# Thirteen residual stages: mixture-of-experts FFNs and four kinds of attention

A Trainium2 kernel in raw Bass, and a series of changes to it. Each change is traced through the code, then its result is given.

The kernel keeps the residual `X` for 2048 tokens in SBUF and runs the thirteen entries of `STAGES` over it: routed or plain feed-forward layers and four attention variants. Every engine has its own program that walks the same `stages` list, and each stage record holds how far the shared semaphores (`w_ready`, `x_done`, `xt_lo` and others) had been counted before that stage. SP loads weight pieces into the four `RAW` slots, Pool splits most of them into high and low float32r parts, PE multiplies into eight PSUM banks, and ACT and DVE do the activations, masks and most of the residual adds. Semaphores alone order the engines. In `attn2` a loop over the eight batches projects queries, keys and values, runs 32 heads through masked softmax, and adds the output projection to `X`, with small tables loaded by DMAs that count on `c_in`.

## The inputs

The reference program's inputs, by name, type and shape:

~~~text
L0_attn_hidden_states: float32 [8, 256, 256]
L0_attn_Wq: float32 [2048, 256]
L0_attn_Wk: float32 [2048, 256]
L0_attn_Wv: float32 [4096, 256]
L0_attn_Wo: float32 [256, 4096]
L0_attn_Wq_conv: float32 [2048, 128, 4]
L0_attn_bq_conv: float32 [2048]
L0_attn_Wk_conv: float32 [2048, 128, 4]
L0_attn_bk_conv: float32 [2048]
L0_attn_Wg: float32 [16, 256]
L0_attn_bg: float32 [16]
L0_attn_Wb: float32 [16, 256]
L0_attn_bb: float32 [16]
L0_ffn_gate_w: float32 [256, 7]
L0_ffn_expert_bias: float32 [7]
L0_ffn_shared_w1: float32 [1, 256, 256]
L0_ffn_shared_w2: float32 [1, 128, 256]
L0_ffn_routed_w1: float32 [7, 256, 256]
L0_ffn_routed_w2: float32 [7, 128, 256]
L1_attn_w_qkv: float32 [768, 256]
L1_attn_w_swiglu: float32 [2048, 256]
L1_attn_w_out: float32 [256, 1024]
L1_ffn_gate_w: float32 [8, 256]
L1_ffn_w1: float32 [8, 176, 256]
L1_ffn_w2: float32 [8, 176, 256]
L1_ffn_w3: float32 [8, 256, 176]
L1_ffn_sw1: float32 [352, 256]
L1_ffn_sw2: float32 [352, 256]
L1_ffn_sw3: float32 [256, 352]
L2_attn_wq: float32 [256, 256]
L2_attn_bq: float32 [256]
L2_attn_wk: float32 [256, 256]
L2_attn_bk: float32 [256]
L2_attn_wv: float32 [256, 256]
L2_attn_bv: float32 [256]
L2_attn_wo: float32 [256, 256]
L2_attn_bo: float32 [256]
L2_ffn_Wsh_up: float32 [2, 256, 128]
L2_ffn_Wsh_down: float32 [2, 128, 256]
L2_ffn_Wrt_up: float32 [16, 256, 128]
L2_ffn_Wrt_down: float32 [16, 128, 256]
L2_ffn_W_router: float32 [256, 16]
L3_attn_Wq: float32 [16, 256]
L3_attn_Wk: float32 [16, 256]
L3_attn_Wog: float32 [256, 256]
L3_attn_Wig: float32 [256, 256]
L3_attn_g_weight: float32 [256]
L3_ffn_W_router: float32 [8, 256]
L3_ffn_W_sgate: float32 [1, 256]
L3_ffn_Ws_gate_up: float32 [256, 1408]
L3_ffn_Ws_down: float32 [704, 256]
L3_ffn_We_gate_up: float32 [8, 256, 352]
L3_ffn_We_down: float32 [8, 176, 256]
~~~

## The kernel

This version passes the check below. Parts that the changes do not touch are left out, as marked.

~~~python
import concourse.bass as bass
from concourse import mybir
from contextlib import ExitStack
from types import SimpleNamespace as NS
F32 = mybir.dt.float32
F32R = mybir.dt.float32r
BF16 = mybir.dt.bfloat16
I32 = mybir.dt.int32
ACT = mybir.ActivationFunctionType
ALU = mybir.AluOpType
AX = mybir.AxisListType
P = 128
B, S, D = 8, 256, 256
T = B * S
NT = T // P
KC = D // P
W = 512
NW = T // W
LN_EPS = 1e-5
L0_E, L0_F = 7, 128
L0_CAP = max(1, T // L0_E)
SHIFTS = (26, 22, 18, 14, 10, 6, 2, 0)
# ... lines 23 to 26 left out
HK, VE_W, CK = 16, 256, 4
VC = VE_W // P
Q_COL, K_COL = 0, KC * P
CONV_Q, CONV_K = 2 * KC * P, 2 * KC * P + CK * P
WV_COL = CONV_K + CK * P
WO_COL = WV_COL + VC * D
HEAD_COLS = WO_COL + VC * D
PIECES = 4
PIECE = HEAD_COLS // PIECES
PAIRS = HK // 2
STEPS = 2 * NW
AFT_EPS, AFT_FLOOR = 1.1920929e-07, 1e-6
NH, HD = 32, 8
HPR = 32 // HD
FAR = 1e30
GK, GC = 16, 32
NGC = S // GC
GLA_EPS = 1e-5
TRI = S + P
FFNS = {
    'L0': NS(J=L0_E + 1, comb=(1, L0_E + 1), R=L0_E, E=8, act=ACT.Silu, gated=True, scale=0.5, router=0),
    'L1': NS(J=14, comb=(0, 11), R=L1_E, E=8, act=ACT.Silu, gated=True, scale=0.5, router=1),
    'AFT': NS(J=L1_DFF // P, comb=(0, 0), R=0, E=0, act=ACT.Silu, gated=True, scale=1.0, router=None),
    'L2': NS(J=L2_E + L2_SH, comb=(0, L2_E), R=L2_E, E=16, act=ACT.Gelu, gated=False, scale=0.5, router=2),
    'L3': NS(J=17, comb=(0, 17), R=L3_E + 1, E=10, act=ACT.Silu, gated=True, scale=0.5, router=3),
}
for _f in FFNS.values():
    _f.cols = (2 if _f.gated else 1) * KC * P + D
    _f.softmax = 16 if _f.E == 16 else 8
MAXW = max(_f.J * _f.cols for _f in FFNS.values())
RAW_SLOTS, RAW_COLS = 4, 768
STAGES = ['ffn:L0','attn0','ffn:L0','ffn:L1','attn1','ffn:AFT','ffn:L1','ffn:L2','attn2','ffn:L2','ffn:L3','attn3','ffn:L3']
def build(nc, d, out):
    with ExitStack() as ctx:
        def size_of(shape, dt):
            n = 2 if dt == BF16 else 4
            for s in shape[1:]:
                n *= s
            return -(-n // 64) * 64
        class Region:
            def __init__(self, lo, hi):
                self.hi, self.at = hi, lo
            def put(self, name, shape, dt=F32):
                t = nc.alloc_sbuf_tensor_at(name, shape, dt, offset=self.at)
                self.at += size_of(shape, dt)
                assert self.at <= self.hi, (name, self.at - self.hi)
                return t
        main = Region(-(-nc.sbuf_base // 64) * 64, nc.sbuf_usable_end)
        X = main.put('X', [P, NT, D])
        XTH = main.put('XTH', [P, KC, T], F32R)
        XTL = main.put('XTL', [P, KC, T], F32R)
        RAW = main.put('RAW', [P, RAW_SLOTS, RAW_COLS])
        IDZ = main.put('IDZ', [P, S])
        TAB = main.put('TAB', [P, 2, P])
        ID, BLK, ONE = TAB[:, 0, :], TAB[0:112, 1, 0:112], TAB[0:112, 1, 112:113]
        IDB = main.put('IDB', [P, P], BF16)
        CSH = main.put('CSH', [112, len(SHIFTS)], I32)
        RWR = main.put('RWR', [P, 4, KC, 16])
        RWH = main.put('RWH', [P, 4, KC, 16], F32R)
        RWL = main.put('RWL', [P, 4, KC, 16], F32R)
        EB = main.put('EB', [P, 8])
        ST6 = main.put('ST6', [P, NT, 6])
        MV = main.put('MV', [P, NT, 2])
        VE = main.put('VE', [P, 2 * NT])
        SD = main.put('SD', [P, 2 * NT])
        RS = main.put('RS', [P, 2 * NT])
        xn0 = main.at
        XN = main.put('XN', [P, NT, D])
        a0, a1 = main.at, nc.sbuf_usable_end
        r = Region(a0, a1)
        WH = r.put('WH', [P, MAXW], F32R)
        WL = r.put('WL', [P, MAXW], F32R)
        a2 = r.at
        SEL = r.put('SEL', [112, 17 * P], BF16)
        HH = r.put('HH', [P, 2, W], F32R)
        HL = r.put('HL', [P, 2, W], F32R)
        r = Region(r.at - 2 * size_of([P, 2, W], F32), r.at)
        LX = r.put('LX', [P, NT, 16])
        LE = r.put('LE', [P, NT, 16])
        RK = r.put('RK', [P, NT, 16])
        CB = r.put('CB', [P, NT, 16])
        SM = r.put('SM', [P, 3, NT])
        C3 = r.put('C3', [P, NT, 48], BF16)
        r = Region(xn0, a0)
        GS = r.put('GS', [P, 2, W])
        HT = r.put('HT', [P, 2, W])
        HF = r.put('HF', [P, 2, W])
        CT3 = r.put('CT3', [48, T], BF16)
        CMP = Region(xn0, a0).put('CMP', [P, 16, NT, 16])
        l0w = FFNS['L0'].J * FFNS['L0'].cols * 4
        r = Region(a0 + l0w, a0 + MAXW * 4)
        SC = r.put('SC', [112, T])
        SG = r.put('SG', [112, T])
        SQ = r.put('SQ', [112, T])
        r = Region(a0 + MAXW * 4 + l0w, a2)
        CT0 = r.put('CT0', [112, 3, T], BF16)
        SCT = r.put('SCT', [8, T])
        LO, CAND, INC = (r.put(n, [112, 1], I32) for n in ('LO', 'CAND', 'INC'))
        CNT, FLG, NF = (r.put(n, [112, 1]) for n in ('CNT', 'FLG', 'NF'))
        r = Region(xn0, a0)
        DEC = r.put('DEC', [P, 2, TRI])
        PF = r.put('PF', [P, 2, TRI])
        PH = r.put('PH', [P, 2, TRI], F32R)
        PL = r.put('PL', [P, 2, TRI], F32R)
        QS = r.put('QS', [P, W])
        KS = r.put('KS', [P, W])
        r = Region(a0, a1)
        HWH = r.put('HWH', [P, 2, HEAD_COLS], F32R)
        HWL = r.put('HWL', [P, 2, HEAD_COLS], F32R)
        MH = r.put('MH', [P, KC, D], F32R)
        ML = r.put('ML', [P, KC, D], F32R)
        BB = r.put('BB', [P, 2, T])
        GB = r.put('GB', [P, 2, T])
        QPH = r.put('QPH', [P, 2, CK - 1 + S + 1], F32R)
        QPL = r.put('QPL', [P, 2, CK - 1 + S + 1], F32R)
        KPH = r.put('KPH', [P, 2, CK - 1 + S + 1], F32R)
        KPL = r.put('KPL', [P, 2, CK - 1 + S + 1], F32R)
        QG = r.put('QG', [P, W])
        QH = r.put('QH', [P, W], F32R)
        QL = r.put('QL', [P, W], F32R)
        KH = r.put('KH', [P, W], F32R)
        KL = r.put('KL', [P, W], F32R)
        v0 = r.at
        VH = r.put('VH', [P, 2, W // P, D], F32R)
        VL = r.put('VL', [P, 2, W // P, D], F32R)
        BG = Region(v0, r.at).put('BG', [2 * HK, T])
        CBIAS = r.put('CBIAS', [P, HK + 1, 2])
        HBIAS = r.put('HBIAS', [P, 2, 2])
        WBG = r.put('WBG', [P, KC, 2 * HK])
        WBGH = r.put('WBGH', [P, KC, 2 * HK], F32R)
        WBGL = r.put('WBGL', [P, KC, 2 * HK], F32R)
        BGB = r.put('BGB', [2 * HK, 1])
        r = Region(a0, a1)
        QKVH = r.put('QKVH', [P, KC, 3 * D], F32R)
        QKVL = r.put('QKVL', [P, KC, 3 * D], F32R)
        CUMR = r.put('CUMR', [P, 2, P])
        CUM = r.put('CUM', [P, 2, P], F32R)
        QKS = r.put('QKS', [P, NT, 2 * D])
        VS = r.put('VS', [P, NT, D])
        JUNK = r.put('JUNK', [P, 4, D])
        WF = r.put('WF', [P, 2, 2 * D])
        WFH = r.put('WFH', [P, 4, 2 * D], F32R)
        WFL = r.put('WFL', [P, 4, 2 * D], F32R)
        DEN = r.put('DEN', [P, D])
        NUM = r.put('NUM', [P, D])
        r = Region(a0, a1)
        AWH = r.put('AWH', [P, 4, KC * D], F32R)
        AWL = r.put('AWL', [P, 4, KC * D], F32R)
        ABIAS = r.put('ABIAS', [P, 3, KC])
        BO = r.put('BO', [P, D])
        HMASK = r.put('HMASK', [P, HPR])
        FMASK = r.put('FMASK', [P, TRI])
        QT = r.put('QT', [P, KC, S])
        KT = r.put('KT', [P, KC, S])
        VT = r.put('VT', [P, KC, S])
        QM = r.put('QM', [P, HPR, KC, S])
        VP = r.put('VP', [P, 2, NH, HD + 1])
        SX = r.put('SX', [P, 3, TRI])
        MN = r.put('MN', [P, 3, 2])
        PX = r.put('PX', [P, 3, TRI])
        PT = r.put('PT', [P, 2, TRI])
        RD = r.put('RD', [P, 2, NH])
        ON = r.put('ON', [P, 2, D])
        OTH = r.put('OTH', [P, KC, S], F32R)
        OTL = r.put('OTL', [P, KC, S], F32R)
        YO = r.put('YO', [P, 2, D])
        r = Region(a0, a1)
        GWH = r.put('GWH', [P, 10, 512], F32R)
        GWL = r.put('GWL', [P, 10, 512], F32R)
        GMASK = r.put('GMASK', [P, B])
        GG = r.put('GG', [P, D])
        TMASK = r.put('TMASK', [P, TRI])
        GQ = r.put('GQ', [P, S])
        GKS = r.put('GKS', [P, S])
        GA = r.put('GA', [P, S])
        CP = r.put('CP', [P, S])
        CI = r.put('CI', [P, S])
        QD = r.put('QD', [P, S])
        KD = r.put('KD', [P, S])
        KCH = r.put('KCH', [P, NGC, S])
        QB = r.put('QB', [P, S])
        AT = r.put('AT', [P, TRI])
        XG = r.put('XG', [P, NT, D])
        OS = r.put('OS', [P, NT, D])
        SL = r.put('SL', [P, NT, D])
        GTH = r.put('GTH', [P, KC, S], F32R)
        GTL = r.put('GTL', [P, KC, S], F32R)
        OB = r.put('OB', [P, 2, D])
        GJ = r.put('GJ', [P, D])
        bank = [ctx.enter_context(nc.psum_tensor(f'bank{i}', [P, W], F32)) for i in range(8)]
        dgates = nc.dram_tensor('dgates', [2 * HK + 1, T], F32).ap()
        dscore = nc.dram_tensor('dscore', [8, T], F32).ap()
        def sem(name):
            return ctx.enter_context(nc.semaphore(name))
# ... lines 221 to 253 left out
        s_done, s_masked, s_exp, s_turned, s_copied, s_pv = (sem(n) for n in (
            's_done', 's_masked', 's_exp', 's_turned', 's_copied', 's_pv'))
        o_rd, o_norm, o_turned, o_hi, o_lo, o_done, o_bias = (sem(n) for n in (
            'o_rd', 'o_norm', 'o_turned', 'o_hi', 'o_lo', 'o_done', 'o_bias'))
        g_in, gq_done, gq_sb, gk_sb, ga_sb, xg_done, xg_kept, kch_ready = (sem(n) for n in (
            'g_in', 'gq_done', 'gq_sb', 'gk_sb', 'ga_sb', 'xg_done', 'xg_kept', 'kch_ready'))
        gqb, gs_done, gs_masked, go_done, go_kept, go_turned, go_hi, go_lo, gg_done, gg_sum, gg_silu, gg_sd, gg_var = (sem(n) for n in (
            'gqb', 'gs_done', 'gs_masked', 'go_done', 'go_kept', 'go_turned', 'go_hi', 'go_lo', 'gg_done', 'gg_sum', 'gg_silu', 'gg_sd', 'gg_var'))
        stages = []
        c = NS(pieces=0, steps=0, prods=0, outs=0, ln=0, tr=0, route=0, l0=0, soft=0, xd=0)
        for s in STAGES:
            kind, _, name = s.partition(':')
            st = NS(kind=kind, name=name, **vars(c))
            if kind == 'ffn':
                st.f = ff = FFNS[name]
                st.ncomb = ff.comb[1] - ff.comb[0]
                c.pieces += ff.J
                c.steps += NW * ff.J
                c.prods += NW * st.ncomb * ff.gated
                c.outs += NW
                c.ln += name != 'AFT'
                c.tr += name != 'AFT'
                c.route += ff.router is not None
                c.l0 += name == 'L0'
                c.soft += name in ('L1', 'L2', 'L3')
                c.xd += NW
            if kind == 'attn0':
                c.pieces += (HK + 1) * PIECES
                c.ln += 1
                c.tr += 1
                c.xd += HK * NW
            if kind == 'attn1':
                c.pieces += KC
                c.ln += 1
                c.tr += 2
            if kind == 'attn2':
                c.pieces += 4
                c.ln += 1
                c.tr += 1
                c.xd += B
            if kind == 'attn3':
                c.pieces += 10
                c.ln += 1
                c.tr += 1
                c.xd += NT
            stages.append(st)
        total = c
        class Steps:
            n = 0
            def __call__(self, ins):
                self.n += 1
                ins.then_inc(dve_step, 1)
                nc.vector.wait_ge(dve_step, self.n)
        step = Steps()
        def f32(ap):
            return ap.bitcast(F32)
        def mm3(o, lhs, rhs, start, stop):
            (lh, ll), (rh, rl) = lhs, rhs
            nc.tensor.matmul(o, lh, rh, start=start, stop=False)
            nc.tensor.matmul(o, lh, rl, start=False, stop=False)
            return nc.tensor.matmul(o, ll, rh, start=False, stop=stop)
        def xt(k, lo, n):
            return XTH[:, k, bass.ds(lo, n)], XTL[:, k, bass.ds(lo, n)]
        RING = (6, 7, 4, 5)
        HALF = NT // 2
        def ln_vector(dve, st):
# ... lines 320 to 324 left out
            step(last)
            nc.vector.tensor_scalar(VE[:, 0:NT], MV[:, :, 1], LN_EPS, None, ALU.add).then_inc(ln_var, 1)
            dve.wait_ge(ln_sd, st.ln + 1)
            step(nc.vector.reciprocal(RS[:, 0:NT], SD[:, 0:NT]))
            for t in range(NT):
                nc.vector.tensor_scalar(XN[:, t, :], X[:, t, :], MV[:, t, 0:1], RS[:, t:t + 1],
                                        ALU.subtract, ALU.mult).then_inc(xn_ready, 1)
        def ln_scalar(act, st):
            act.wait_ge(ln_var, st.ln + 1)
            nc.scalar.activation(SD[:, 0:NT], VE[:, 0:NT], ACT.Sqrt).then_inc(ln_sd, 1)
        def turn_tensor(pe, n, src, ready, before):
            for p in range(HALF):
                pe.wait_ge(ready, before + 2 * p + 2)
                if p >= len(RING):
                    pe.wait_ge(xt_lo, n * HALF + p - len(RING) + 1)
# ... lines 340 to 345 left out
        def turn_scalar(act, n):
            for p in range(HALF):
                act.wait_ge(turned, n * HALF + p + 1)
                o = bank[RING[p % len(RING)]][:, :].rearrange('p (k t) -> p k t', k=KC)
                nc.scalar.activation(XTH[:, :, p * 2 * P:(p + 1) * 2 * P], o, ACT.Copy).then_inc(xt_hi, 1)
        def turn_vector(dve, n):
            for p in range(HALF):
                dve.wait_ge(xt_hi, n * HALF + p + 1)
                o = bank[RING[p % len(RING)]][:, :].rearrange('p (k t) -> p k t', k=KC)
                nc.vector.tensor_tensor(XTL[:, :, p * 2 * P:(p + 1) * 2 * P], o,
                                        f32(XTH[:, :, p * 2 * P:(p + 1) * 2 * P]), ALU.subtract).then_inc(xt_lo, 1)
        LG = bank[1][:, 0:NT * 16].rearrange('p (t e) -> p t e', e=16)
        def route_tensor(pe, st):
            ff = st.f
            pe.wait_ge(xt_lo, (st.tr + 1) * HALF)
            pe.wait_ge(consts, 3)
            for t in range(NT):
# ... lines 363 to 365 left out
            last.then_inc(logits, 1)
            pe.wait_ge(comb_ready, st.route + 1)
            if st.name != 'L0':
                for t in range(NT):
# ... lines 370 to 373 left out
            for half in range(2):
                if half:
                    pe.wait_ge(sct_c, 2 * st.l0 + 1)
                for t in range(8):
                    last = nc.tensor.transpose(bank[4 + t // 4][0:8, (t % 4) * P:(t % 4 + 1) * P],
                                               CB[:, 8 * half + t, 0:8], ID)
                last.then_inc(sct_t, 1)
            for n in range(len(SHIFTS)):
                pe.wait_ge(flags, len(SHIFTS) * st.l0 + n + 1)
                nc.tensor.matmul(bank[4][0:112, 0:1], BLK, FLG[:, :], start=True, stop=True).then_inc(nflags, 1)
        def route_scalar(act, st):
            ff = st.f
            act.wait_ge(soft_in, st.route + 1)
            if st.name == 'L0':
                nc.scalar.activation(LE[:, :, 0:8], LX[:, :, 0:8], ACT.Sigmoid).then_inc(soft_out, 1)
                for half in range(2):
                    act.wait_ge(sct_t, 2 * st.l0 + half + 1)
                    for q in range(2):
                        last = nc.scalar.activation(SCT[:, (2 * half + q) * W:(2 * half + q + 1) * W],
# ... lines 393 to 417 left out
        def route_vector(dve, st):
# ... lines 419 to 432 left out
            E, R = ff.softmax, ff.R
# ... lines 434 to 450 left out
        def capacity_vector(dve, st):
            dve.wait_ge(score_in, 16 * L0_E * (st.l0 + 1))
            step(nc.vector.memset(LO[:, :], 0))
            for n, shift in enumerate(SHIFTS):
                step(nc.vector.tensor_tensor(CAND[:, :], LO[:, :], CSH[:, n:n + 1], ALU.bitwise_or))
                step(nc.vector.tensor_scalar(SG[:, :], SC[:, :], f32(CAND[:, :]), None, ALU.is_ge, ALU.add,
                                             accum_out=CNT[:, :]))
                nc.vector.tensor_scalar(FLG[:, :], CNT[:, :], float(L0_CAP), None, ALU.is_ge).then_inc(flags, 1)
                dve.wait_ge(nflags, len(SHIFTS) * st.l0 + n + 1)
                step(nc.vector.tensor_scalar(NF[:, :], bank[4][0:112, 0:1], 1.0, 1.0, ALU.max, ALU.subtract))
                step(nc.vector.tensor_scalar(INC[:, :], NF[:, :], float(1 << shift), None, ALU.mult))
# ... lines 462 to 475 left out
        def ffn_tensor(pe, st):
            ff = st.f
            pe.wait_ge(xt_lo, (st.tr + (st.name != 'AFT')) * HALF)
            with pe.Fori(0, NW) as i:
                tok = nc.tensor.snap(i * W)
                before = nc.tensor.snap(i * ff.J + st.steps)
                def down(j):
                    pe.wait_ge(h_ready, before + (j + 1))
                    col = j * ff.cols + ff.cols - D
                    for u in range(W // P):
# ... lines 486 to 491 left out
                for j in range(ff.J):
                    pe.wait_ge(w_ready, st.pieces + j + 1)
                    weighted = ff.comb[0] <= j < ff.comb[1]
                    for m in range(2 if ff.gated else 1):
# ... lines 496 to 499 left out
                    if weighted:
                        if j == ff.comb[0]:
                            pe.wait_ge(comb_t, st.route + 1)
                            pe.wait_ge(sel_in, 16 * (st.route + 1))
                        if st.name == 'L0':
                            for part in range(3):
# ... lines 506 to 514 left out
        def ffn_scalar(act, st):
            ff = st.f
            with act.Fori(0, NW) as i:
                before = nc.scalar.snap(i * ff.J + st.steps)
                for j in range(ff.J):
                    act.wait_ge(up_done, before + (j + 1))
                    nc.scalar.activation(GS[:, j % 2, :], bank[j % 2][:, :], ff.act).then_inc(act_done, 1)
                    if j >= 2:
                        act.wait_ge(down_done, before + (j - 1))
                    act.wait_ge(h_done, before + (j + 1))
                    nc.scalar.activation(HH[:, j % 2, :], HF[:, j % 2, :], ACT.Copy).then_inc(hh_done, 1)
        def ffn_vector(dve, st):
            ff = st.f
            with dve.Fori(0, NW) as i:
                before = nc.vector.snap(i * ff.J + st.steps)
                prods = nc.vector.snap(i * st.ncomb + st.prods)
                for j in range(ff.J):
                    a = j % 2
                    weighted = ff.comb[0] <= j < ff.comb[1]
                    dve.wait_ge(act_done, before + (j + 1))
                    src = GS
                    if ff.gated and weighted:
                        nc.vector.tensor_tensor(HT[:, a, :], GS[:, a, :], bank[2 + a][:, :], ALU.mult).then_inc(prod_done, 1)
                        dve.wait_ge(prod_done, prods + (j - ff.comb[0] + 1))
                        src = HT
                    if weighted:
# ... lines 541 to 545 left out
                    if j >= 2:
                        dve.wait_ge(down_done, before + (j - 1))
                    dve.wait_ge(hh_done, before + (j + 1))
                    nc.vector.tensor_tensor(HL[:, a, :], HF[:, a, :], f32(HH[:, a, :]), ALU.subtract).then_inc(h_ready, 1)
                dve.wait_ge(down_done, before + ff.J)
                tile = nc.vector.snap(i * (W // P))
                for q in range(2):
                    x = X[:, bass.ds(tile + 2 * q, 2), :]
                    last = nc.vector.scalar_tensor_tensor(x, bank[6 + q][:, :].rearrange('p (t d) -> p t d', t=2),
                                                          ff.scale, x, ALU.mult, ALU.add)
                last.then_inc(x_done, 1)
        def decay0_tensor(pe, st):
            pe.wait_ge(xt_lo, (st.tr + 1) * HALF)
            pe.wait_ge(a_split, 2)
            for n in range(NW):
# ... lines 561 to 566 left out
        def attn0_tensor(pe, st):
            decay0_tensor(pe, st)
            with pe.Fori(0, PAIRS) as i:
# ... lines 570 to 572 left out
                def weights(hh, col, n=P):
                    return HWH[:, hh, col:col + n], HWL[:, hh, col:col + n]
                def scores(s):
                    pe.wait_ge(qk_ready, done * 2 + 2 * (s + 1))
                    if s:
                        pe.wait_ge(x_done, done + (st.xd + s))
                    for b in range(2):
                        t0 = b * S
# ... lines 581 to 596 left out
                for s in range(STEPS):
                    hh, n = divmod(s, NW)
                    if n == 0:
                        pe.wait_ge(w_ready, pieces + PIECES * (hh + 1))
                        if hh:
                            pe.wait_ge(v_ready, done + s)
# ... lines 603 to 641 left out
                def scores_hi(s):
                    act.wait_ge(p_done, done + (s + 1))
                    nc.scalar.activation(PH[:, :, :], PF[:, :, :], ACT.Copy).then_inc(p_hi, 1)
# ... lines 645 to 687 left out
                def weigh(s):
                    dve.wait_ge(dec_done, done + (s + 1))
                    dve.wait_ge(sc_done, done + (s + 1))
                    for b in range(2):
                        last = nc.vector.tensor_tensor(PF[:, b, :], bank[6 + b][:, 0:TRI], DEC[:, b, :], ALU.mult)
                    last.then_inc(p_done, 1)
                def scores_lo(s):
                    dve.wait_ge(p_hi, done + (s + 1))
                    nc.vector.tensor_tensor(PL[:, :, :], PF[:, :, :], f32(PH[:, :, :]), ALU.subtract).then_inc(p_ready, 1)
                def add(s):
                    tile = (s % NW) * (W // P)
                    dve.wait_ge(pv_done, done + (NW + s + 1))
                    for b in range(2):
                        x = X[:, tile + 2 * b:tile + 2 * b + 2, :]
                        last = nc.vector.tensor_tensor(x, bank[6 + b][:, :].rearrange('p (t d) -> p t d', t=2), x, ALU.add)
                    last.then_inc(x_done, 1)
# ... lines 704 to 739 left out
            def piece_lo(parity, slot, split):
                part = slice(slot * PIECE, (slot + 1) * PIECE)
                pool.wait_ge(w_hi, split)
                nc.gpsimd.tensor_tensor(HWL[:, parity, part], RAW[:, slot, 0:PIECE], f32(HWH[:, parity, part]),
                                        ALU.subtract).then_inc(w_ready, 1)
# ... lines 745 to 863 left out
            def weigh(t):
                dve.wait_ge(aft_w, t + 1)
                nc.vector.tensor_tensor(WF[:, t % 2, 0:D], WF[:, t % 2, D:2 * D], VS[:, t, :], ALU.mult).then_inc(aft_wv, 1)
            def divide(t):
                dve.wait_ge(cum_done, t + 1)
                step(nc.vector.tensor_scalar(DEN[:, :], bank[t % 4][:, D:2 * D], AFT_FLOOR, None, ALU.add))
                step(nc.vector.reciprocal(DEN[:, :], DEN[:, :]))
                step(nc.vector.tensor_tensor(NUM[:, :], DEN[:, :], bank[t % 4][:, 0:D], ALU.mult))
                nc.vector.tensor_tensor(XN[:, t, :], NUM[:, :], QKS[:, t, 0:D], ALU.mult).then_inc(y_ready, 1)
# ... lines 873 to 880 left out
        def attn1_pool(pool, st):
            for t in range(NT):
                pool.wait_ge(xn_ready, st.ln * NT + t + 1)
                nc.gpsimd.tensor_tensor(X[:, t, :], X[:, t, :], XN[:, t, :], ALU.add).then_inc(x_plus, 1)
            split_pieces(pool, st, KC, 3 * D, lambda j: QKVH[:, j, :], lambda j: QKVL[:, j, :])
# ... lines 886 to 888 left out
        def attn2_tensor(pe, st):
            pe.wait_ge(xt_lo, (st.tr + 1) * HALF)
            pe.wait_ge(w_ready, st.pieces + 4)
            pe.wait_ge(c_ones, 1)
            with pe.Fori(0, B) as i:
# ... lines 894 to 911 left out
                def scores(h):
# ... lines 913 to 917 left out
                    nc.tensor.matmul(o[:, 0:P], QM[rows, j, c, 0:P], KT[rows, c, 0:P], start=True, stop=True)
                    nc.tensor.matmul(o[:, P:TRI], QM[rows, j, c, P:S], KT[rows, c, 0:S], start=True, stop=True).then_inc(s_done, 1)
                def turn(h):
                    pe.wait_ge(s_exp, heads + (h + 1))
# ... lines 922 to 928 left out
                    last.then_inc(s_turned, 1)
                def values(h):
                    pe.wait_ge(s_copied, heads + (h + 1))
                    col = slice(h * (HD + 1), (h + 1) * (HD + 1))
                    a = h % 2
                    nc.tensor.matmul(bank[0][:, col], PT[:, a, 0:P], VP[:, 0, h, :], start=True, stop=True)
                    nc.tensor.matmul(bank[1][:, col], PT[:, a, P:S], VP[:, 0, h, :], start=True, stop=False)
                    nc.tensor.matmul(bank[1][:, col], PT[:, a, S:TRI], VP[:, 1, h, :], start=False, stop=True).then_inc(s_pv, 1)
                for n in range(NH + 3):
                    if n < NH:
# ... lines 939 to 947 left out
                last.then_inc(o_turned, 1)
                pe.wait_ge(o_lo, one)
                for t in range(2):
                    for c in range(KC):
                        part = slice(t * P, (t + 1) * P)
                        last = mm3(bank[3][:, t * D:(t + 1) * D], (OTH[:, c, part], OTL[:, c, part]),
                                   (AWH[:, 3, c * D:(c + 1) * D], AWL[:, 3, c * D:(c + 1) * D]), c == 0, c == KC - 1)
                last.then_inc(o_done, 1)
        def attn2_scalar(act, st):
            act.wait_ge(c_in, 80)
            with act.Fori(0, B) as i:
                heads = nc.scalar.snap(i * NH)
                three = nc.scalar.snap(i * 3)
                one = nc.scalar.snap(i + 1)
                for m, dst in enumerate((QT, KT, VT)):
                    act.wait_ge(proj_done, three + (m + 1))
                    for c in range(KC):
                        nc.scalar.activation(dst[:, c, :], bank[m][:, c * S:(c + 1) * S], ACT.Identity,
                                             bias=ABIAS[:, m, c:c + 1]).then_inc(qkv_sb, 1)
                for h in range(NH):
                    act.wait_ge(s_masked, heads + (h + 1))
                    if h >= 3:
                        act.wait_ge(s_turned, heads + (h - 2))
                    nc.scalar.activation(PX[:, h % 3, 0:P], SX[:, h % 3, 0:P], ACT.Exp, scale=-1.0, bias=MN[:, h % 3, 0:1])
                    nc.scalar.activation(PX[:, h % 3, P:TRI], SX[:, h % 3, P:TRI], ACT.Exp, scale=-1.0,
                                         bias=MN[:, h % 3, 1:2]).then_inc(s_exp, 1)
                act.wait_ge(o_turned, one)
                nc.scalar.activation(OTH[:, :, :], bank[2][:, :].rearrange('p (c t) -> p c t', c=KC), ACT.Copy).then_inc(o_hi, 1)
        def attn2_vector(dve, st):
            nc.vector.memset(VP[:, :, :, HD:HD + 1], 1.0).then_inc(c_ones, 1)
            nc.vector.sem_inc(o_bias, 1)
            dve.wait_ge(c_in, 80)
            with dve.Fori(0, B) as i:
                heads = nc.vector.snap(i * NH)
                six = nc.vector.snap(i * 6)
                one = nc.vector.snap(i + 1)
                two = nc.vector.snap(i * 2 + 2)
                tile = nc.vector.snap(i * 2)
                dve.wait_ge(qkv_sb, six + 2)
                for j in range(HPR):
                    last = nc.vector.tensor_scalar(QM[:, j, :, :], QT[:, :, :], HMASK[:, j:j + 1], None, ALU.mult)
                last.then_inc(qm_ready, 1)
                def mask(h):
                    for n, part in enumerate((slice(0, P), slice(P, TRI))):
                        last = nc.vector.tensor_tensor_reduce(out=SX[:, h % 3, part], in0=bank[4 + h % 3][:, part], in1=FMASK[:, part],
                                                              scale=1.0, scalar=3e38, op0=ALU.add, op1=ALU.min,
                                                              accum_out=MN[:, h % 3, n:n + 1])
                    last.then_inc(s_masked, 1)
                def copy(h):
                    if h < 0:
                        dve.wait_ge(vt_turned, one)
                        nc.vector.tensor_copy(VP[:, h + 2, :, 0:HD], bank[3][:, (h + 2) * D:(h + 3) * D]
                                              .rearrange('p (h d) -> p h d', d=HD)).then_inc(vp_ready, 1)
                        return
                    dve.wait_ge(s_turned, heads + (h + 1))
                    if h >= 2:
                        dve.wait_ge(s_pv, heads + (h - 1))
                    nc.vector.tensor_copy(PT[:, h % 2, :], bank[(7, 3)[h % 2]][:, 0:TRI]).then_inc(s_copied, 1)
                for n in range(NH + 2):
                    if n < NH:
                        dve.wait_ge(s_done, heads + (n + 1))
                        if n >= 3:
                            dve.wait_ge(s_exp, heads + (n - 2))
                    copy(n - 2)
                    if n < NH:
                        mask(n)
                dve.wait_ge(s_pv, heads + NH)
                for t in range(2):
                    o = bank[t][:, 0:NH * (HD + 1)].rearrange('p (h d) -> p h d', d=HD + 1)
                    last = nc.vector.reciprocal(RD[:, t, :], o[:, :, HD])
                last.then_inc(o_rd, 1)
                dve.wait_ge(o_rd, one)
                for t in range(2):
                    o = bank[t][:, 0:NH * (HD + 1)].rearrange('p (h d) -> p h d', d=HD + 1)
                    nc.vector.tensor_tensor(ON[:, t, :].rearrange('p (h d) -> p h d', d=HD), o[:, :, 0:HD],
                                            RD[:, t, :].unsqueeze(2).to_broadcast([P, NH, HD]), ALU.mult).then_inc(o_norm, 1)
                dve.wait_ge(o_hi, one)
                nc.vector.tensor_tensor(OTL[:, :, :], bank[2][:, :].rearrange('p (c t) -> p c t', c=KC), f32(OTH[:, :, :]),
                                        ALU.subtract).then_inc(o_lo, 1)
                dve.wait_ge(o_done, one)
                nc.vector.tensor_tensor(YO[:, :, :], bank[3][:, :].rearrange('p (t d) -> p t d', t=2),
                                        BO[:, :].unsqueeze(1).to_broadcast([P, 2, D]), ALU.add).then_inc(o_bias, 1)
                dve.wait_ge(o_bias, one + 1)
                x = X[:, bass.ds(tile, 2), :]
                nc.vector.tensor_tensor(x, x, YO[:, :, :], ALU.add).then_inc(x_done, 1)
        def attn2_sync(sp, st):
            for t, name in ((ABIAS, 'abias'), (HMASK, 'hmask'), (FMASK, 'fmask')):
                sp.dma_start(t[tuple([slice(None)] * len(t.shape))], d[name]).then_inc(c_in, 16)
            sp.dma_start(BO[:, :], d['bo'].to_broadcast([P, D])).then_inc(c_in, 16)
            sp.dma_start(YO[:, 0, :], d['bo'].to_broadcast([P, D])).then_inc(c_in, 16)
        def attn3_tensor(pe, st):
            pe.wait_ge(xt_lo, (st.tr + 1) * HALF)
            pe.wait_ge(w_ready, st.pieces + 10)
            for m in range(2):
                for b in range(B):
                    for k in range(KC):
                        n = (m * KC + k) * B + b
                        w = slice(n % 4 * P, (n % 4 + 1) * P)
                        last = mm3(bank[m][:, 0:S], (GWH[:, n // 4, w], GWL[:, n // 4, w]), xt(k, b * S, S),
                                   b == 0 and k == 0, b == B - 1 and k == KC - 1)
                last.then_inc(gq_done, 1)
            for t in range(NT):
                if t >= 4 and t % 2 == 0:
                    pe.wait_ge(xg_kept, t // 2 - 1)
                for k in range(KC):
                    last = mm3(bank[2 + t // 2 % 2][:, t % 2 * D:(t % 2 + 1) * D], xt(k, t * P, P),
                               (GWH[:, 8, k * D:(k + 1) * D], GWL[:, 8, k * D:(k + 1) * D]), k == 0, k == KC - 1)
                if t % 2:
                    last.then_inc(xg_done, 1)
            pe.wait_ge(kch_ready, 1)
            with pe.Fori(0, B) as i:
                one = nc.tensor.snap(i + 1)
                tile = nc.tensor.snap(i * 2)
                pe.wait_ge(gqb, one)
                for c in range(NGC):
                    q = QB[:, c * GC:(c + 1) * GC]
                    last = nc.tensor.matmul(bank[4][:, c * GC:(c + 1) * GC], KCH[:, c, 0:P], q, start=True, stop=True)
                    if c >= NGC // 2:
                        last = nc.tensor.matmul(bank[4][:, P + c * GC:P + (c + 1) * GC], KCH[:, c, P:S], q, start=True, stop=True)
                last.then_inc(gs_done, 1)
                pe.wait_ge(gs_masked, one)
                nc.tensor.matmul(bank[5][:, 0:D], AT[:, 0:P], XN[:, bass.ds(tile, 1), :].rearrange('p a d -> p (a d)'), start=True, stop=True)
                nc.tensor.matmul(bank[5][:, D:2 * D], AT[:, P:S], XN[:, bass.ds(tile, 1), :].rearrange('p a d -> p (a d)'), start=True, stop=False)
                nc.tensor.matmul(bank[5][:, D:2 * D], AT[:, S:TRI], XN[:, bass.ds(tile + 1, 1), :].rearrange('p a d -> p (a d)'),
                                 start=False, stop=True).then_inc(go_done, 1)
                pe.wait_ge(go_kept, one)
                for t in range(2):
                    for c in range(KC):
                        last = nc.tensor.transpose(bank[6][:, c * S + t * P:c * S + (t + 1) * P], OB[:, t, c * P:(c + 1) * P], ID)
                last.then_inc(go_turned, 1)
                pe.wait_ge(go_lo, one)
                for t in range(2):
                    for c in range(KC):
                        part = slice(t * P, (t + 1) * P)
                        last = mm3(bank[7][:, t * D:(t + 1) * D], (GTH[:, c, part], GTL[:, c, part]),
                                   (GWH[:, 9, c * D:(c + 1) * D], GWL[:, 9, c * D:(c + 1) * D]), c == 0, c == KC - 1)
                last.then_inc(gg_done, 1)
        def attn3_scalar(act, st):
            act.wait_ge(gq_done, 2)
            nc.scalar.activation(GKS[:, :], bank[1][:, 0:S], ACT.Sigmoid).then_inc(gk_sb, 1)
            act.wait_ge(gk_sb, 1)
            nc.scalar.activation(GA[:, :], GKS[:, :], ACT.Sigmoid, scale=-1.0).then_inc(ga_sb, 1)
            nc.scalar.activation(GQ[:, :], bank[0][:, 0:S], ACT.Silu).then_inc(gq_sb, 1)
            for n in range(HALF):
                act.wait_ge(xg_done, n + 1)
# ... lines 1093 to 1100 left out
        def attn3_vector(dve, st):
# ... lines 1102 to 1118 left out
            with dve.Fori(0, B) as i:
                one = nc.vector.snap(i + 1)
                tile = nc.vector.snap(i * 2)
                nc.vector.tensor_scalar(QB[:, :], QD[:, :], GMASK[:, bass.ds(i, 1)], None, ALU.mult).then_inc(gqb, 1)
                dve.wait_ge(gs_done, one)
                nc.vector.tensor_tensor(AT[:, :], bank[4][:, 0:TRI], TMASK[:, :], ALU.mult).then_inc(gs_masked, 1)
# ... lines 1125 to 1136 left out
            for t in range(NT):
                step(nc.vector.scalar_tensor_tensor(OS[:, t, :], OS[:, t, :], RS[:, t:t + 1], GG[:, :], ALU.mult, ALU.mult))
                dve.wait_ge(gg_silu, t // 2 + 1)
                step(nc.vector.tensor_tensor(OS[:, t, :], OS[:, t, :], SL[:, t, :], ALU.mult))
                nc.vector.tensor_tensor(X[:, t, :], X[:, t, :], OS[:, t, :], ALU.add).then_inc(x_done, 1)
        def attn3_scalar_end(act, st):
            act.wait_ge(gg_sum, B)
# ... lines 1144 to 1146 left out
            for n in range(HALF):
                nc.scalar.activation(SL[:, 2 * n:2 * n + 2, :], XG[:, 2 * n:2 * n + 2, :], ACT.Silu).then_inc(gg_silu, 1)
            act.wait_ge(kch_ready, 2)
            nc.scalar.activation(SD[:, 0:NT], VE[:, 0:NT], ACT.Sqrt).then_inc(gg_sd, 1)
        def attn3_sync(sp, st):
            sp.dma_start(GMASK[:, :], d['gmask']).then_inc(g_in, 16)
            sp.dma_start(TMASK[:, :], d['tmask']).then_inc(g_in, 16)
            sp.dma_start(GG[:, :], d['gg'].to_broadcast([P, D])).then_inc(g_in, 16)
        block = ctx.enter_context(nc.Block())
        def load_pieces(sp, st, src, count, cols):
            for j in range(count):
                n = st.pieces + j
                if n >= RAW_SLOTS:
                    sp.wait_ge(w_ready, n - RAW_SLOTS + 1)
                sp.dma_start(RAW[:, n % RAW_SLOTS, 0:cols], src[j, :, :]).then_inc(raw_in[n % RAW_SLOTS], 16)
        @block.sync
        def _(sp):
# ... lines 1164 to 1167 left out
            sp.dma_start(CSH[:, :], d['bits']).then_inc(ld_c, 16)
            sp.dma_start(EB[:, :], d['ebias'].to_broadcast([P, 8])).then_inc(ld_c, 16)
            for st in stages:
                if st.kind == 'ffn':
                    load_pieces(sp, st, d['w' + st.name], st.f.J, st.f.cols)
                    if st.name == 'L0':
                        sp.wait_ge(sct_c, 2 * (st.l0 + 1))
                        sp.dma_start(dscore, SCT[:, :]).then_inc(score_out, 16)
                        sp.wait_ge(score_out, 16 * (st.l0 + 1))
                        for e in range(L0_E):
                            sp.dma_start(SC[16 * e:16 * e + 16, :], dscore[e:e + 1, :].to_broadcast([16, T]))\
                              .then_inc(score_in, 16)
                if st.kind != 'ffn' and st.xd:
                    sp.wait_ge(x_done, st.xd)
                if st.kind == 'attn0':
                    attn0_sync(sp, st)
                if st.kind == 'attn1':
                    sp.dma_start(CUMR[:, :, :], d['cum']).then_inc(b_in, 16)
                    load_pieces(sp, st, d['wqkv'], KC, 3 * D)
                if st.kind == 'attn2':
                    attn2_sync(sp, st)
                    load_pieces(sp, st, d['wattn2'], 4, KC * D)
                if st.kind == 'attn3':
                    attn3_sync(sp, st)
                    load_pieces(sp, st, d['wattn3'], 10, 512)
            sp.wait_ge(x_done, total.xd)
            sp.dma_start(out.rearrange('(t p) d -> p t d', p=P), X[:, :, :]).then_inc(st_out, 16)
            sp.wait_ge(st_out, 16)
        def split_pieces(pool, st, count, cols, hi, lo):
            for j in range(count):
                n = st.pieces + j
                slot = RAW[:, n % RAW_SLOTS, 0:cols]
                pool.wait_ge(raw_in[n % RAW_SLOTS], 16 * (n // RAW_SLOTS + 1))
                nc.gpsimd.tensor_copy(hi(j), slot).then_inc(w_hi, 1)
                pool.wait_ge(w_hi, n + 1)
                nc.gpsimd.tensor_tensor(lo(j), slot, f32(hi(j)), ALU.subtract).then_inc(w_ready, 1)
        @block.gpsimd
        def _(pool):
            for st in stages:
                if st.xd:
                    pool.wait_ge(x_done, st.xd)
                if st.kind == 'attn0':
                    attn0_pool(pool, st)
# ... lines 1211 to 1218 left out
                if st.kind == 'ffn':
                    rows = 112 if st.name == 'L0' else 3 * st.f.R
                    if rows:
                        pool.dma_start(SEL[0:rows, 0:st.f.comb[1] * P], d['sel' + st.name]).then_inc(sel_in, 16)
                    cols = st.f.cols
                    split_pieces(pool, st, st.f.J, cols, lambda j: WH[:, j * cols:(j + 1) * cols],
# ... lines 1225 to 1264 left out
        def _(dve):
# ... lines 1266 to 1271 left out
            for st in stages:
                if st.xd:
                    dve.wait_ge(x_done, st.xd)
                if st.name != 'AFT':
                    ln_vector(dve, st)
# ... lines 1277 to 1290 left out
def kernel(**a):
# ... lines 1292 to 1294 left out
    def chunks(w):
        return w.reshape(KC, P, -1, P).transpose(2, 1, 0, 3).reshape(-1, P, KC * P)
    def padded(w, rows):
        return np.concatenate([w, np.zeros((rows - w.shape[0],) + w.shape[1:], w.dtype)])
    def ffn_weights(gate, up, down):
        parts = [chunks(w) for w in (gate, up) if w is not None] + [down.reshape(-1, P, D)]
        return np.ascontiguousarray(np.concatenate(parts, axis=2))
    def selector(rows, width, expert_of):
        s = np.zeros((rows, width), np.float32)
        for u in range(width):
            for row in expert_of(u):
                s[row, u] = 1.0
        return s
# ... lines 1308 to 1376 left out
    for name, v in q.items():
        arrays['in_' + name] = np.ascontiguousarray(v)
        aps[name] = nc.dram_tensor('in_' + name, v.shape, mybir.dt.from_np(v.dtype), kind='ExternalInput').ap()
    out = nc.dram_tensor('out', (T, D), F32, kind='ExternalOutput').ap()
# ... lines 1381 to 1383 left out
~~~

## The check

Each version is built for the chip and then run in the instruction-level simulator with its race detector on. The run must end, and the outputs must be finite and agree with the reference within bounds. A version can fail by a data race (a PSUM bank conflict among them), a semaphore race, a deadlock, NaN or inf, wrong values, a read of memory that it has not written, or a refusal by the build. The simulator fills memory that was never written with NaN and refuses most reads of bytes that still belong to an earlier tile.

## Change 1, to the kernel above

This one passes the check and is taken as given; a later change starts from it.

~~~diff
--- before.py
+++ after.py
@@ -43,16 +43,25 @@
 NGC = S // GC
 GLA_EPS = 1e-5
 TRI = S + P
+class Layer:
+    def __init__(self, J, comb, R, E, act, gated, scale, router):
+        self.J, self.comb, self.R, self.E = J, comb, R, E
+        self.act, self.gated, self.scale, self.router = act, gated, scale, router
+        self.ncomb = comb[1] - comb[0]
+        self.cols = (2 if gated else 1) * KC * P + D
+        self.softmax = 16 if E == 16 else 8
+class Stage:
+    def __init__(self, kind, name, before):
+        self.kind, self.name = kind, name
+        self.f = FFNS[name] if kind == 'ffn' else None
+        (self.pieces, self.steps, self.prods, self.ln, self.tr, self.route, self.l0, self.soft, self.xd) = before
 FFNS = {
-    'L0': NS(J=L0_E + 1, comb=(1, L0_E + 1), R=L0_E, E=8, act=ACT.Silu, gated=True, scale=0.5, router=0),
-    'L1': NS(J=14, comb=(0, 11), R=L1_E, E=8, act=ACT.Silu, gated=True, scale=0.5, router=1),
-    'AFT': NS(J=L1_DFF // P, comb=(0, 0), R=0, E=0, act=ACT.Silu, gated=True, scale=1.0, router=None),
-    'L2': NS(J=L2_E + L2_SH, comb=(0, L2_E), R=L2_E, E=16, act=ACT.Gelu, gated=False, scale=0.5, router=2),
-    'L3': NS(J=17, comb=(0, 17), R=L3_E + 1, E=10, act=ACT.Silu, gated=True, scale=0.5, router=3),
+    'L0': Layer(J=L0_E + 1, comb=(1, L0_E + 1), R=L0_E, E=8, act=ACT.Silu, gated=True, scale=0.5, router=0),
+    'L1': Layer(J=14, comb=(0, 11), R=L1_E, E=8, act=ACT.Silu, gated=True, scale=0.5, router=1),
+    'AFT': Layer(J=L1_DFF // P, comb=(0, 0), R=0, E=0, act=ACT.Silu, gated=True, scale=1.0, router=None),
+    'L2': Layer(J=L2_E + L2_SH, comb=(0, L2_E), R=L2_E, E=16, act=ACT.Gelu, gated=False, scale=0.5, router=2),
+    'L3': Layer(J=17, comb=(0, 17), R=L3_E + 1, E=10, act=ACT.Silu, gated=True, scale=0.5, router=3),
 }
-for _f in FFNS.values():
-    _f.cols = (2 if _f.gated else 1) * KC * P + D
-    _f.softmax = 16 if _f.E == 16 else 8
 MAXW = max(_f.J * _f.cols for _f in FFNS.values())
 RAW_SLOTS, RAW_COLS = 4, 768
 STAGES = ['ffn:L0','attn0','ffn:L0','ffn:L1','attn1','ffn:AFT','ffn:L1','ffn:L2','attn2','ffn:L2','ffn:L3','attn3','ffn:L3']
~~~

## Change 2, to the kernel above

~~~diff
--- before.py
+++ after.py
@@ -954,7 +954,7 @@
                                    (AWH[:, 3, c * D:(c + 1) * D], AWL[:, 3, c * D:(c + 1) * D]), c == 0, c == KC - 1)
                 last.then_inc(o_done, 1)
         def attn2_scalar(act, st):
-            act.wait_ge(c_in, 80)
+            act.wait_ge(c_in, 64)
             with act.Fori(0, B) as i:
                 heads = nc.scalar.snap(i * NH)
                 three = nc.scalar.snap(i * 3)
~~~

The wait on `c_in` at the head of `attn2_scalar` goes from 80 to 64, while `attn2_sync` still issues five DMAs that each add 16. Two things are to be checked: whether `c_in` at 64 guarantees that the `ABIAS` load has landed before the `ACT.Identity` activations read it, and whether `attn2_vector` still orders its reads of `HMASK`, `FMASK` and `BO` after their loads.

`attn2_sync` issues five DMAs in a row, into `ABIAS`, `HMASK`, `FMASK`, `BO` and `YO[:, 0, :]`, with no wait between them. Each adds 16 to `c_in`, so the total is 80, and 64 is one DMA short of it. The Trainium skill's page "DMA: Bandwidth & Descriptors" says that completion is not in order per issuing engine, and that DMAs in flight on one semaphore can fill each other's count.

Increments of `HMASK`, `FMASK`, `BO` and `YO` can stand in for missing ones of `ABIAS`, so the count can reach 64 while `ABIAS`, although issued first, is still landing. `act.wait_ge(c_in, 64)` then passes, and the `ACT.Identity` activations read `bias=ABIAS[:, m, c:c + 1]`. Their other wait, on `proj_done`, is given by PE, which waits for `w_ready` and `c_ones`; the memset behind `c_ones` stands before the vector engine's own `c_in` wait. No other wait on `c_in` stands ahead of these reads in the first trip.

`attn2_vector` keeps `dve.wait_ge(c_in, 80)`, which needs all five loads, so its reads are ordered. The scalar wait at 64 can be met by different sets of DMAs, which is a semaphore race.

Verdict: it fails with a semaphore race.

Result: the version failed with a semaphore race.

~~~text
SemaphoreRace: Activation (I-9718) waits for semaphore $189 c_in >= 64, which can be met by SP (I-483) (incremented it to 16), SP (I-484) (incremented it to 32), SP (I-485) (incremented it to 48), SP (I-486) (incremented it to 64) and also by SP (I-484) (incremented it to 32), SP (I-485) (incremented it to 48), SP (I-486) (incremented it to 64), SP (I-487) (incremented it to 80): on hardware the wait may pass after either.
~~~

## Change 3, on top of change 1

~~~diff
--- before.py
+++ after.py
@@ -1,7 +1,6 @@
 import concourse.bass as bass
 from concourse import mybir
 from contextlib import ExitStack
-from types import SimpleNamespace as NS
 F32 = mybir.dt.float32
 F32R = mybir.dt.float32r
 BF16 = mybir.dt.bfloat16
@@ -269,44 +268,34 @@
         gqb, gs_done, gs_masked, go_done, go_kept, go_turned, go_hi, go_lo, gg_done, gg_sum, gg_silu, gg_sd, gg_var = (sem(n) for n in (
             'gqb', 'gs_done', 'gs_masked', 'go_done', 'go_kept', 'go_turned', 'go_hi', 'go_lo', 'gg_done', 'gg_sum', 'gg_silu', 'gg_sd', 'gg_var'))
         stages = []
-        c = NS(pieces=0, steps=0, prods=0, outs=0, ln=0, tr=0, route=0, l0=0, soft=0, xd=0)
+        pieces = steps = prods = ln = tr = route = l0 = soft = xd = 0
         for s in STAGES:
             kind, _, name = s.partition(':')
-            st = NS(kind=kind, name=name, **vars(c))
+            st = Stage(kind, name, (pieces, steps, prods, ln, tr, route, l0, soft, xd))
             if kind == 'ffn':
-                st.f = ff = FFNS[name]
-                st.ncomb = ff.comb[1] - ff.comb[0]
-                c.pieces += ff.J
-                c.steps += NW * ff.J
-                c.prods += NW * st.ncomb * ff.gated
-                c.outs += NW
-                c.ln += name != 'AFT'
-                c.tr += name != 'AFT'
-                c.route += ff.router is not None
-                c.l0 += name == 'L0'
-                c.soft += name in ('L1', 'L2', 'L3')
-                c.xd += NW
+                pieces += st.f.J
+                steps += NW * st.f.J
+                prods += NW * st.f.ncomb * st.f.gated
+                route += st.f.router is not None
+                l0 += name == 'L0'
+                soft += name in ('L1', 'L2', 'L3')
+                xd += NW
+            if name != 'AFT':
+                ln += 1
+                tr += 1
             if kind == 'attn0':
-                c.pieces += (HK + 1) * PIECES
-                c.ln += 1
-                c.tr += 1
-                c.xd += HK * NW
+                pieces += (HK + 1) * PIECES
+                xd += HK * NW
             if kind == 'attn1':
-                c.pieces += KC
-                c.ln += 1
-                c.tr += 2
+                pieces += KC
+                tr += 1
             if kind == 'attn2':
-                c.pieces += 4
-                c.ln += 1
-                c.tr += 1
-                c.xd += B
+                pieces += 4
+                xd += B
             if kind == 'attn3':
-                c.pieces += 10
-                c.ln += 1
-                c.tr += 1
-                c.xd += NT
+                pieces += 10
+                xd += NT
             stages.append(st)
-        total = c
         class Steps:
             n = 0
             def __call__(self, ins):
@@ -536,7 +525,7 @@
             ff = st.f
             with dve.Fori(0, NW) as i:
                 before = nc.vector.snap(i * ff.J + st.steps)
-                prods = nc.vector.snap(i * st.ncomb + st.prods)
+                prods = nc.vector.snap(i * st.f.ncomb + st.prods)
                 for j in range(ff.J):
                     a = j % 2
                     weighted = ff.comb[0] <= j < ff.comb[1]
@@ -963,7 +952,7 @@
                                    (AWH[:, 3, c * D:(c + 1) * D], AWL[:, 3, c * D:(c + 1) * D]), c == 0, c == KC - 1)
                 last.then_inc(o_done, 1)
         def attn2_scalar(act, st):
-            act.wait_ge(c_in, 80)
+            act.wait_ge(c_in, 64)
             with act.Fori(0, B) as i:
                 heads = nc.scalar.snap(i * NH)
                 three = nc.scalar.snap(i * 3)
@@ -985,7 +974,7 @@
         def attn2_vector(dve, st):
             nc.vector.memset(VP[:, :, :, HD:HD + 1], 1.0).then_inc(c_ones, 1)
             nc.vector.sem_inc(o_bias, 1)
-            dve.wait_ge(c_in, 80)
+            dve.wait_ge(c_in, 64)
             with dve.Fori(0, B) as i:
                 heads = nc.vector.snap(i * NH)
                 six = nc.vector.snap(i * 6)
@@ -1043,7 +1032,6 @@
             for t, name in ((ABIAS, 'abias'), (HMASK, 'hmask'), (FMASK, 'fmask')):
                 sp.dma_start(t[tuple([slice(None)] * len(t.shape))], d[name]).then_inc(c_in, 16)
             sp.dma_start(BO[:, :], d['bo'].to_broadcast([P, D])).then_inc(c_in, 16)
-            sp.dma_start(YO[:, 0, :], d['bo'].to_broadcast([P, D])).then_inc(c_in, 16)
         def attn3_tensor(pe, st):
             pe.wait_ge(xt_lo, (st.tr + 1) * HALF)
             pe.wait_ge(w_ready, st.pieces + 10)
@@ -1199,7 +1187,7 @@
                 if st.kind == 'attn3':
                     attn3_sync(sp, st)
                     load_pieces(sp, st, d['wattn3'], 10, 512)
-            sp.wait_ge(x_done, total.xd)
+            sp.wait_ge(x_done, xd)
             sp.dma_start(out.rearrange('(t p) d -> p t d', p=P), X[:, :, :]).then_inc(st_out, 16)
             sp.wait_ge(st_out, 16)
         def split_pieces(pool, st, count, cols, hi, lo):
~~~

Stage records become `Stage` objects fed from plain counters, the `NS` import goes, and the DMA into `YO` is dropped with both `c_in` waits lowered to 64. Two things are to be checked: whether every stage gets the same `ln`, `tr`, `xd` and other counts as before with no removed name still read, and whether `c_in` at 64 covers every remaining load in `attn2_sync`.

For an attention stage `partition(':')` leaves `name` empty, so `if name != 'AFT'` adds one to `ln` and `tr` in every stage but `ffn:AFT`. `attn1` adds a second `tr`, which makes its old 2. `xd` grows by 4 per FFN stage, 64, 8 and 16 for `attn0`, `attn2` and `attn3`: 88 before `attn2` and 124 at the end, which `sp.wait_ge(x_done, xd)` reads. The tuple is built before the additions, in the order in which `Stage` unpacks it. `ffn_vector` now reads `st.f.ncomb`, which `Layer` sets, and no printed line still reads `NS`, `total` or `outs`. The counts hold.

`attn2_sync` now issues four DMAs, into `ABIAS`, `HMASK`, `FMASK` and `BO`, each adding 16. Their sum is exactly 64, so three complete ones and part of the fourth stay below it. Both waits at 64 pass only when all four have landed. The dropped load fed nothing: the vector engine writes all of `YO[:, :, :]` from `bank[3]` and `BO`, then waits for `o_bias` before its only read.

Verdict: it passes the check.

Result: the version passed the check.

## Change 4, to the kernel above

~~~diff
--- before.py
+++ after.py
@@ -976,7 +976,7 @@
         def attn2_vector(dve, st):
             nc.vector.memset(VP[:, :, :, HD:HD + 1], 1.0).then_inc(c_ones, 1)
             nc.vector.sem_inc(o_bias, 1)
-            dve.wait_ge(c_in, 80)
+            dve.wait_ge(c_in, 64)
             with dve.Fori(0, B) as i:
                 heads = nc.vector.snap(i * NH)
                 six = nc.vector.snap(i * 6)
~~~

The wait on `c_in` at the head of `attn2_vector` goes from 80 to 64, while `attn2_scalar` keeps 80 and `attn2_sync` keeps five DMAs. Two things are to be checked: whether the wait on `qkv_sb` orders the reads of `HMASK`, `FMASK` and `BO` after all five loads, and whether the DMA into `YO[:, 0, :]` has landed before the vector engine writes `YO`.

After its `c_in` wait `attn2_vector` only takes snaps before `dve.wait_ge(qkv_sb, six + 2)`, which asks for 2 in the first trip. `attn2_scalar` gives those increments from activations that stand behind `act.wait_ge(c_in, 80)`, the full 5 * 16. `HMASK` in the `QM` products, `FMASK` in `mask` and `BO` in the `YO` add all come later on the vector engine, so `qkv_sb` orders them after all five loads.

The vector engine writes `YO` only after `o_done`, later still, so the DMA into `YO[:, 0, :]` has landed by then.

What decides is the wait `dve.wait_ge(c_in, 64)` itself. Five DMAs are in flight on one semaphore, and any four of them give 64: the first four, or the last four with `ABIAS` outstanding. The Trainium skill's page "DMA: Bandwidth & Descriptors" says that completion does not follow issue order, so the value does not tell which loads are done. The check counts such a wait as a semaphore race. A chip would not be harmed here, because `qkv_sb` holds every read back.

Verdict: it fails with a semaphore race.

Result: the version failed with a semaphore race.

~~~text
SemaphoreRace: DVE (I-12823) waits for semaphore $189 c_in >= 64, which can be met by SP (I-483) (incremented it to 16), SP (I-484) (incremented it to 32), SP (I-485) (incremented it to 48), SP (I-486) (incremented it to 64) and also by SP (I-484) (incremented it to 32), SP (I-485) (incremented it to 48), SP (I-486) (incremented it to 64), SP (I-487) (incremented it to 80): on hardware the wait may pass after either.
~~~
